# A change to a kernel

A Trainium2 kernel in raw Bass. Each change is traced through the code before it is run; then its result is given, and at the end why.

## The inputs

The reference program's inputs, by name, type and shape:

~~~text
L0_attn_x: float32 [8, 512, 128]
L0_attn_Wq: float32 [128, 128]
L0_attn_bq: float32 [128]
L0_attn_Wk: float32 [128, 128]
L0_attn_bk: float32 [128]
L0_attn_Wv: float32 [128, 128]
L0_attn_bv: float32 [128]
L0_attn_Wo: float32 [128, 128]
L0_attn_bo: float32 [128]
L0_ffn_W1: float32 [8, 128, 512]
L0_ffn_b1: float32 [8, 512]
L0_ffn_W2: float32 [8, 512, 128]
L0_ffn_b2: float32 [8, 128]
L0_ffn_Wr: float32 [128, 8]
L0_ffn_br: float32 [8]
L1_attn_Wq: float32 [128, 128]
L1_attn_Wk: float32 [128, 128]
L1_attn_Wv: float32 [128, 128]
L1_attn_Wo: float32 [128, 128]
L1_ffn_router_w: float32 [16, 128]
L1_ffn_router_b: float32 [16]
L1_ffn_w1: float32 [16, 128, 512]
L1_ffn_b1: float32 [16, 512]
L1_ffn_w2: float32 [16, 512, 128]
L1_ffn_b2: float32 [16, 128]
~~~

## The kernel

This version passes the check below. Parts that the changes do not touch are left out, as marked.

~~~python
from contextlib import ExitStack
import concourse.bass as bass
import numpy as np
from concourse import mybir
ALU = mybir.AluOpType
ACT = mybir.ActivationFunctionType
F32 = mybir.dt.float32
BF16 = mybir.dt.bfloat16
I32 = mybir.dt.int32
U32 = mybir.dt.uint32
AX_X = mybir.AxisListType.X
P = 128
D = 128
BATCHES, SEQ = 8, 512
TOKENS = BATCHES * SEQ
NT = TOKENS // P
GT = SEQ // P
NG = NT // GT
# ... lines 19 to 29 left out
assert CAPACITY == S1 * P and NG * E1 == P
PAIRS = 2 * TOKENS
REGION = TOKENS + S0 * P
PADDING = float(2 ** 20)
SPARE = MOE[0]["tiles"] * S0 * P - PAIRS
ROW = D + 1
WROW = FC * P + FC * D + FC + D
FFN0, ATTN, FFN1, LINATTN = range(4)
SUBLAYERS = [FFN0, ATTN, FFN0, FFN1, LINATTN, FFN1]
# ... lines 39 to 59 left out
BLOCKS = 20
FRONTS = 4
# ... lines 62 to 66 left out
assert SOON <= -(-(KNOWN * GT * P * 2 - E0 * (S0 * P - 1)) // (S0 * P))
def constant_layout():
    at, out = 0, {}
    for name, n in [("ident", P), ("before", P), ("ones", P), ("tokid", NT), ("eoff", E1),
# ... lines 71 to 73 left out
        out[name] = (at, n)
        at += n
    return out, at
def constants():
# ... lines 78 to 86 left out
    put("tokid", np.arange(NT)[None, :] * P + p[:, None])
    put("eoff", np.arange(E1))
    put("region", np.arange(E1) * REGION)
    put("spare", PAIRS + np.arange(BLOCKS)[None, :] * P + p[:, None])
# ... lines 91 to 107 left out
def weight_layout():
    at, out = 0, {}
    for name, n in WEIGHTS:
        out[name] = (at, n)
        at += n
    return out, at
def build(nc, x_in, cst_in, w_in, ex0_in, ex1_in, out):
# ... lines 115 to 118 left out
    with ctx:
        def sb(name, shape, dt=F32):
            return ctx.enter_context(nc.sbuf_tensor(name, shape, dt))
        def sem(name):
            return ctx.enter_context(nc.semaphore(name))
        X = sb("X", [P, NT, D])
        CST = sb("CST", [P, CN])
        WT = sb("WT", [P, WN])
        BST = sb("BST", [P, NT, 6])
        LN = sb("LN", [P, 12, NT])
        MEAN, RSTD = LN[:, 0, :], LN[:, 1, :]
        YC = sb("YC", [P, 2, 2, GT, D])
        GATE = sb("GATE", [P, 2, NT])
# ... lines 132 to 145 left out
        class Carver:
            def __init__(self):
                self.at = 0
            def __call__(self, shape, dt=F32, rows=P):
                n = int(np.prod(shape)) * (2 if dt == BF16 else 4)
                assert n % 4 == 0
                n //= 4
                assert self.at + n <= ARENA, (self.at, n)
                v = arena[0:rows, self.at:self.at + n]
                self.at += n
                if dt != F32:
                    v = v.bitcast(dt)
                names = "abcde"[:len(shape)]
                if len(shape) > 1:
                    v = v.rearrange(f"p ({' '.join(names)}) -> p {' '.join(names)}",
                                    **{k: s for k, s in zip(names[:-1], shape[:-1])})
                return v
        cv = Carver()
        LG = cv([GT, E1])
        TOP = cv([2, GT, 8])
        WHICH = cv([2, GT, 8], U32)
        WF = cv([GT, E1])
        OH = cv([2, GT, E1])
        PL = cv([2, GT, E1])
        MB = cv([2, GT, E1], BF16)
        SUM = cv([NG + 1, E1], BF16)
        SUMF = cv([E1])
        BEST = cv([2, NT])
        PICK = cv([2, NT])
        R1 = cv([20, NT])
        SLOT = cv([2, NT], U32)
        SEG = cv([E0 + NG * E0 + 1])
        SW = cv([5, NG * E0 + 1])
        SC = cv([4])
        ET = cv([1], I32)
        TS = cv([1], I32)
        CNT = cv([E0], I32)
        ET0 = cv([1], I32)
        TS0 = cv([1], I32)
        FULL = cv([E0])
        TAKEN = cv([E0])
        XRB = cv([2, 2, GT, ROW])
        RKB = cv([2, GT * E0])
        shared = cv.at
        XR = cv([2, NT, ROW])
        WE = cv([RING, WROW])
        XP = cv([XRING, MAIN, ROW])
        XPT = cv([PAIR, MAIN * P])
        HT = cv([PAIR, FC, MAIN * P])
        YS = cv([BLOCKS, D])
        ID = cv([BLOCKS], U32)
        KEY = cv([3, E1])
        LOWER = cv([E1, E1])
# ... lines 199 to 204 stand in the diff
        assert cv.at >= behind
        QH = cv([HI_RING, 2, SEQ], BF16)
        KH = cv([HI_RING, 2, SEQ], BF16)
        VA = cv([V_RING * GT, 2, 4, VPAIR])
        MX = cv([2, 4, GT])
        NMB = cv([2, 4 * GT], BF16)
        NMT = cv([8 * GT], BF16)
        OT = cv([SEQ])
        RD = cv([GT, 4, 2])
        AO = cv([GT, D])
        AT = cv([SEQ])
        QF = cv([2, SEQ])
        QT = cv([2, SEQ])
        QR = cv([2, SEQ])
        QP = cv([PARTS, 2, SEQ], BF16)
        cv = Carver()
        cv.at = behind
        LQM = cv([2, SEQ])
        LQE = cv([2, SEQ])
        LQF = cv([2, SEQ])
        LKM = cv([2, GT, D])
        LKE = cv([2, GT, D])
        LKF = cv([2, GT, D])
        LV = cv([2, GT, D + 1])
        BD = cv([2, D + HEADS])
        LRD = cv([2, GT, HEADS])
        LDN = cv([2, GT, HEADS])
        LAO = cv([2, GT, D])
        LAT = cv([2, SEQ])
        FILL = sb("FILL", [P, S1, ROW])
        ones_bf = sb("ones_bf", [P, P], BF16)
        before_bf = sb("before_bf", [P, P], BF16)
        BUFS = [nc.dram_tensor("dispatched0", (E0 * REGION + SPARE, ROW), F32).ap(),
                nc.dram_tensor("dispatched1", (E1 * REGION, ROW), F32).ap(),
                nc.dram_tensor("dispatched2", (E1 * REGION, ROW), F32).ap()]
        YK = nc.dram_tensor("expert_out", (PAIRS + BLOCKS * P, D), F32).ap()
        QKD = nc.dram_tensor("qk_products", (BATCHES, 2, PRODUCTS, P, SEQ), BF16).ap()
        s_rows = [sem(f"rows_in{c}") for c in range(max(XCHUNKS, XRING))]
        s_cst, s_wt = sem("cst_loaded"), sem("weights_loaded")
        s_zero, s_fill0 = sem("zeros_made"), sem("fill_rows_made")
        s_cleared, s_cleared2 = sem("scratch_cleared"), sem("second_scratch_cleared")
        s_dve, s_pool_chain = sem("dve_step"), sem("pool_step")
        s_xs, s_tr, s_xt = sem("xs_ready"), sem("xs_transposed"), sem("xt_ready")
        s_row = sem("rows_copied")
        s_batch = [sem(f"batch_dispatched{u}") for u in range(2)]
        s_stats, s_rk = sem("batch_stats_ready"), sem("ranks_copied")
        s_lg, s_lgc = sem("logits_done"), sem("logits_copied")
        s_gap, s_ex = sem("score_gap_ready"), sem("gap_exp_ready")
        s_id = sem("tile_ids_ready")
        s_sum = sem("choices_summed")
        s_mask, s_rank = sem("chosen_ready"), sem("ranks_done")
        s_counts, s_tiles, s_tails = sem("counts_done"), sem("tiles_ready"), sem("tails_cleared")
        s_sum1, s_counts1, s_late = sem("last_choices_summed"), sem("late_counts_done"), sem("late_tiles_ready")
        s_known, s_soon_counts, s_soon = sem("first_choices_summed"), sem("first_counts_done"), sem("first_tiles_ready")
        s_first = sem("first_rows_dispatched")
        s_slot, s_disp = sem("slots_ready"), sem("rows_dispatched")
        s_we = [sem(f"expert_in{r}") for r in range(RING)]
        s_xpt, s_xpc = sem("tile_transposed"), sem("tile_copied")
        s_h, s_g = sem("hidden_done"), sem("gelu_done")
        s_y, s_yc = sem("y_done"), sem("y_copied")
        s_yo = [sem(f"y_scattered{r}") for r in range(BLOCKS // S0)]
# ... lines 266 to 271 stand in the diff
        s_fn, s_fx, s_ft = sem("route_scale_ready"), sem("route_rows_ready"), sem("route_rows_turned")
        s_fc, s_wr, s_rope_in = sem("route_rows_copied"), sem("router_loaded"), sem("rope_loaded")
        s_st1, s_rs1 = sem("front_stats_ready"), sem("front_rstd_ready")
        s_xs2, s_tr2, s_xt2 = sem("batch_rows_ready"), sem("batch_rows_transposed"), sem("batch_rows_copied")
        s_av0 = sem("av_bank_cleared")
        s_v7, s_d7 = sem("last_variance_ready"), sem("last_deviation_ready")
        s_d0 = sem("first_deviation_ready")
        s_rot0, s_hi0, s_r10 = sem("first_half_roped"), sem("first_hi_half"), sem("first_rest1_half")
        s_mid0, s_lo0 = sem("first_mid_half"), sem("first_lo_half")
        s_va, s_fill = sem("v_copied"), sem("stack_filled")
        s_st = [sem(f"stack_in{r}") for r in range(QK_RING)]
        s_hi_in = [sem(f"upper_stack_in{r}") for r in range(HI_RING)]
        s_nmi = [sem(f"max_rows_in{r}") for r in range(QK_RING)]
        s_e, s_exp = sem("scores_done"), sem("exp_done")
        s_m, s_mr = sem("max_scores_done"), sem("max_done")
        s_nmt = sem("negmax_turned")
        s_av, s_ot = sem("av_done"), sem("av_copied")
        s_tp, s_td = sem("av_transposed"), sem("av_normalised")
        s_ap, s_at, s_op, s_od = sem("ao_transposed"), sem("at_copied"), sem("wo_done"), sem("residual_done")
        s_lq, s_lqe, s_lqf = sem("lin_q_done"), sem("lin_q_exp"), sem("lin_q_ready")
        s_lk, s_lke, s_lkf = sem("lin_kv_done"), sem("lin_k_exp"), sem("lin_k_ready")
        s_lv, s_kv, s_bd = sem("lin_v_ready"), sem("kv_done"), sem("kv_masked")
        s_ln, s_lao, s_la, s_lat = sem("lin_num_done"), sem("lin_out_ready"), sem("lin_out_t"), sem("lin_at_copied")
        s_lo2, s_lres = sem("lin_wo_done"), sem("lin_residual_done")
        s_l1v, s_l1d, s_l1x = sem("lin_variance_ready"), sem("lin_deviation_ready"), sem("lin_rows_ready")
        s_l1t, s_l1c = sem("lin_rows_turned"), sem("lin_rows_copied")
        s_l2v, s_l2d, s_l2x = sem("next_variance_ready"), sem("next_deviation_ready"), sem("next_rows_ready")
        s_l2t, s_l2c = sem("next_rows_turned"), sem("next_rows_copied")
        s_l1m, s_l2m = sem("lin_rows_centred"), sem("next_rows_centred")
        s_root, s_end = sem("last_roots_ready"), sem("last_deviations_ready")
        s_lmin, s_pl = sem("negative_part_ready"), sem("ranks_read")
        block = ctx.enter_context(nc.Block())
        def ffn_of(L):
            return sum(k in (FFN0, FFN1) for k in SUBLAYERS[:L])
        FFNS = [k for k in SUBLAYERS if k in (FFN0, FFN1)]
        def moe_of(f):
            return MOE[0 if FFNS[f] == FFN0 else 1]
        def first_kind(f):
            return sum(k == FFN0 for k in FFNS[:f])
        TILES0 = [sum(moe_of(j)["tiles"] for j in range(f)) for f in range(len(FFNS) + 1)]
        def expert_loads(f, tau):
            return sum(len(range(tau % RING, moe_of(j)["tiles"], RING)) for j in range(f)) + tau // RING + 1
        def row_loads(f, tau):
            before = sum(len(range(tau % XRING, moe_of(j)["tiles"], XRING)) for j in range(f))
# ... lines 316 to 328 left out
        def opens(L):
            return SUBLAYERS[L] == FFN1 and L + 1 < len(SUBLAYERS)
# ... lines 331 to 333 left out
        def sent_for(L):
            n = sum(k in (FFN0, FFN1) and not under_attention(j) for j, k in enumerate(SUBLAYERS[:L + 1]))
            return 16 * 2 * NT * n - 16 * 2 * GT * KNOWN
        def hidden_chunk(S, q):
            return bank(q, 0, S * P)
        def under_attention(L):
            return L > 0 and SUBLAYERS[L - 1] == ATTN
        def prepares(L):
            return SUBLAYERS[L] == FFN0 and L + 1 < len(SUBLAYERS) and SUBLAYERS[L + 1] == ATTN
        def combined_within(L):
            return NG - 2 if prepares(L) or carries(L) else 0
        def carries(L):
            return SUBLAYERS[L] == FFN0 and L + 1 < len(SUBLAYERS) and SUBLAYERS[L + 1] == FFN1
        def hidden_route(L):
            return L > 0
        def buffer_of(L):
            return BUFS[0 if SUBLAYERS[L] == FFN0 else sum(k == FFN1 for k in SUBLAYERS[:L + 1])]
        def tiles_to(b):
            return min(MOE[0]["tiles"], ((b + 1) * GT * P * 2 + E0 * (S0 * P - 1)) // (S0 * P))
        def rows0(L):
            return NG * sum(k in (ATTN, LINATTN) for k in SUBLAYERS[:L])
        def early_tiles(L):
            return SOON if L == 0 else BEGUN if under_attention(L) else 0
        def begin(L):
            return early_tiles(L) if under_attention(L) else 0
        def outputs_of(L, b):
            return max(tiles_to(b), early_tiles(L) + E0 - 1 if early_tiles(L) else 0)
        def start_of(L, b):
            if b >= NG - 2:
                return MOE[0]["tiles"] + 1 + 2 * (b - NG + 2)
            if carries(L):
                return max(tiles_to(b) + 4, early_tiles(L) + E0 + 3 + 2 * b)
            return max(tiles_to(b) + 6, early_tiles(L) + E0 + 4 + 2 * b)
        def place_of(L, b):
            return start_of(L, b) + 5
        def starting(L, c):
            return [b for b in range(NG) if start_of(L, b) == c]
        def early_starting(L, c):
            return [b for b in range(combined_within(L)) if start_of(L, b) == c]
        def placing(L, c):
            return [b for b in range(NG) if place_of(L, b) == c]
        def last_step(L):
            return place_of(L, NG - 1)
        FIRST = start_of(0, 0)
        def load_outputs(eng, L, b):
            f, u = ffn_of(L), b % 2
            src = YK[0:PAIRS, :].rearrange("(k t p) c -> p k t c", k=2, p=P)
            if f * NG + b >= 2:
# ... lines 382 to 387 stand in the diff
        def batch(n):
            return 0 <= n < NG
        class Chain:
            def __init__(self, eng, s):
                self.eng, self.s, self.n = eng, s, 0
            def __call__(self, ins):
                ins.then_inc(self.s, 1)
                self.n += 1
                self.eng.wait_ge(self.s, self.n)
            def many(self, *all_ins):
                for ins in all_ins:
                    ins.then_inc(self.s, 1)
                self.n += len(all_ins)
                self.eng.wait_ge(self.s, self.n)
        @block.sync
        def _(sp):
            xs, n = x_in.rearrange("(t p) d -> p t d", p=P), NT // XCHUNKS
            for c in range(XCHUNKS):
                sp.dma_start(X[:, n * c:n * c + n, :], xs[:, n * c:n * c + n, :]).then_inc(s_rows[c], 16)
                if c == 0:
                    rope = CL["rope_c"][0]
                    sp.dma_start(CST[:, 0:rope], cst_in[:, 0:rope]).then_inc(s_cst, 16)
                    sp.dma_start(WT[:, 0:ROUTER], w_in[:, 0:ROUTER]).then_inc(s_wr, 16)
            sp.dma_start(WT[:, ROUTER:WN], w_in[:, ROUTER:WN]).then_inc(s_wt, 16)
            sp.dma_start(CST[:, rope:CN], cst_in[:, rope:CN]).then_inc(s_rope_in, 16)
            def clear_experts(buf, e, s_done):
                sp.dma_start(buf[e * REGION:e * REGION + CAPACITY, :].rearrange("(p r) c -> p r c", p=P),
                             FILL[:, :, :]).then_inc(s_done, 16)
            sp.wait_ge(s_zero, 1)
            sp.wait_ge(s_fill0, 1)
            for e in range(E1):
                clear_experts(BUFS[1], e, s_cleared)
            for a in range(E0 * REGION, E0 * REGION + SPARE, S0 * P):
                sp.dma_start(BUFS[0][a:a + S0 * P, :].rearrange("(p r) c -> p r c", p=P),
                             FILL[:, 0:S0, :]).then_inc(s_cleared, 16)
            def fetch(L, b):
                load_outputs(sp, L, b)
            def outputs_landed(f, n):
                wait_outputs(sp, f, n)
            def store_queries(b, n):
                sp.dma_start(QKD[b, 0, PARTS * n:PARTS * n + PARTS].rearrange("a r t -> r a t"),
                             QP[:, :, 0, :]).then_inc(s_qd, 16)
            def store_keys(b, n):
                sp.dma_start(QKD[b, 1, PARTS * n:PARTS * n + PARTS].rearrange("a r t -> r a t"),
# ... lines 432 to 455 left out
            def moe(L):
                f = ffn_of(L)
                m, T0 = moe_of(f), TILES0[ffn_of(L)]
                S, tiles, ex = m["S"], m["tiles"], ex_in[SUBLAYERS[L] == FFN1]
# ... lines 460 to 498 left out
                elif soon:
                    for tau in range(RING):
                        expert_in(tau)
                    sp.wait_ge(s_first, 16 * 2 * GT * KNOWN)
                    for tau in range(XRING):
                        rows_in(tau)
                if S == S0:
                    sp.wait_ge(s_tiles, first_kind(f) + 1)
                    for e in range(E0 // 2):
                        end = sp.value_load(CNT[0:1, e:e + 1], min_val=e * REGION, max_val=e * REGION + TOKENS)
                        sp.dma_start(buf[bass.ds(end, S0 * P), :].rearrange("(p r) c -> p r c", p=P),
                                     FILL[:, 0:S0, :]).then_inc(s_tails, 16)
                if not soon:
                    for tau in range(RING):
                        expert_in(tau)
                ahead = soon + under_attention(L)
                for tau in range(RING, ahead):
                    sp.wait_ge(s_yc, T0 + tau - (RING - 1))
                    if not under_attention(L) and tau + XRING - RING < soon:
                        rows_in(tau + XRING - RING)
                    expert_in(tau)
                if S == S0:
                    sp.wait_ge(s_tails, 16 * E0 * (first_kind(f) + 1))
                if under_attention(L):
                    for u in range(2):
                        sp.wait_ge(s_batch[u], 16 * 2 * GT * (NG // 2))
                else:
                    sp.wait_ge(s_disp, sent_for(L))
                if f == 0:
                    sp.wait_ge(s_cleared, CLEARED)
                for tau in range(soon, XRING if not soon else ahead + XRING - RING):
                    rows_in(tau)
                for tau in range(max(ahead, RING), tiles):
                    sp.wait_ge(s_yc, T0 + tau - (RING - 1))
                    rows_in(tau + XRING - RING)
                    expert_in(tau)
                    if prepares(L):
                        first_stacks(tau)
                if prepares(L):
                    sp.wait_ge(s_fill, 2)
                    sp.wait_ge(s_qd, STORES)
                    load_stacks(0)
                if S == S0:
                    for b in (NG - 2, NG - 1):
                        outputs_landed(f, outputs_of(L, b))
                        fetch(L, b)
# ... lines 545 to 551 stand in the diff
            def attention(L):
                def max_rows(G):
                    r = G % QK_RING
                    sp.wait_ge(s_nmt, G + 1)
                    rows = QS[M_ROW:M_ROW + 2, r].rearrange("o h (a t) -> o (h a) t", t=P)
                    for n in range(BLOCKS32):
                        sp.dma_start(rows[:, :, 32 * n:32 * n + 32], NMT[32 * n:32 * n + 32, :]).then_inc(s_nmi[r], 16)
                def store(b):
                    sp.wait_ge(s_lo, b)
                    for n in range(PARTS):
                        store_queries(b, n)
                        store_keys(b, n)
                for G in range(-1, GROUPS):
                    b, g = G // 4, G % 4
                    if HI_RING <= G + 3 < GROUPS:
                        if g == 1:
                            sp.wait_ge(s_qd, STORES * (b + 2))
                        load_stacks(G + 3)
                    if 0 <= G + 1 < GROUPS:
                        max_rows(G + 1)
                    if 0 <= G < E1:
                        clear_experts(BUFS[2], G, s_cleared2)
                    if g == 0 and batch(b + 1):
                        store(b + 1)
            for L, kind in enumerate(SUBLAYERS):
                if kind in (FFN0, FFN1):
                    moe(L)
                elif kind == ATTN:
                    attention(L)
            sp.wait_ge(s_out, 16 * NG)
        @block.gpsimd
        def _(pool):
            nc.gpsimd.memset(FILL[:, :, 0:D], 0.0).then_inc(s_zero, 1)
            chain = Chain(pool, s_pool_chain)
            pool.wait_ge(s_zero, 1)
            pool.memset(FILL[:, :, D:D + 1], PADDING).then_inc(s_fill0, 1)
            pool.wait_ge(s_fill0, 1)
            chain(pool.memset(LN[:, 7, :], -0.5))
            def send(L, t, k):
                first = L == 0 and t < KNOWN * GT
                pool.indirect_dma_start(buffer_of(L), bass.IndirectOffsetOnAxis(ap=SLOT[:, k, t:t + 1], axis=0),
                                        XR[:, k, t, :], None).then_inc(s_first if first else s_disp, 16)
            def moe(L):
# ... lines 595 to 597 left out
                if L == 0:
                    for t in range(NT):
# ... lines 600 to 609 left out
                def scatter(tau):
                    r, at = tau % out_ring(f), tau % out_ring(f) * S
# ... lines 612 to 614 left out
                    for s in range(at, at + size(f, tau)):
                        pool.indirect_dma_start(YK, bass.IndirectOffsetOnAxis(ap=ID[:, s:s + 1], axis=0),
# ... lines 617 to 637 left out
                if carries(L):
                    for n in range(sent, 2 * NT):
                        send_next(n)
            def linear(L):
                f = ffn_of(L + 1)
                def deviation_of(b, s_in, s_out, n):
# ... lines 644 to 649 left out
                    pool.tensor_tensor(a[1], a[9], a[10], ALU.mult).then_inc(s_out, 1)
# ... lines 651 to 658 left out
                for i in range(NG + 2):
                    if batch(i - 2):
                        dispatch(i - 2, 0)
                    if batch(i + 2) and i + 2 >= FRONTS:
                        deviation_of(i + 2, s_l1v, s_l1d, i + 3 - FRONTS)
# ... lines 664 to 717 left out
            def route_rows(L, r):
# ... lines 719 to 724 left out
                for j in range(GT):
                    ins = pool.tensor_scalar(rows[:, 0, j, 0:D], X[:, t0 + j, :], MEAN[:, t0 + j:t0 + j + 1],
# ... lines 727 to 767 left out
            for L, kind in enumerate(SUBLAYERS):
                if kind in (FFN0, FFN1):
                    moe(L)
                elif kind == ATTN:
# ... lines 772 to 775 left out
        def _(act):
# ... lines 777 to 784 left out
            def open_key_part():
                for h in range(2):
                    ins = act.activation(LKM[:, 0, 2 * h:2 * h + 2], FIRST_KV[:, h, :, 0:D], ACT.Relu, scale=-1.0)
                ins.then_inc(s_lmin, 1)
            def front_single(b):
# ... lines 790 to 792 left out
                for j in range(GT):
                    t = b * GT + j
                    ins = act.activation(XS[:, b % 2, j, :], X[:, t, :], ACT.Identity,
                                         bias=LN[:, 8, t:t + 1], scale=RSTD[:, t:t + 1])
                ins.then_inc(s_l1x, 1)
            def scale_rows(b, z):
                act.wait_ge(s_fn, z + b + 1)
                for j in range(GT):
                    t = b * GT + j
                    ins = act.activation(XR[:, 0, t, 0:D], X[:, t, :], ACT.Identity,
                                         bias=LN[:, 8, t:t + 1], scale=RSTD[:, t:t + 1])
# ... lines 804 to 818 left out
            def tile_gelus(f, tau):
                T0, r, S = TILES0[f], tau % RING, size(f, tau)
                func = ACT.Gelu_apprx_tanh if FFNS[f] == FFN0 else ACT.Gelu
# ... lines 822 to 837 left out
            def moe(L):
# ... lines 839 to 852 left out
                def first_rows():
                    act.wait_ge(s_d0, 1)
                    for j in range(GT):
                        ins = act.activation(XS[:, 0, j, :], X[:, j, :], ACT.Identity,
                                             bias=LN[:, 8, j:j + 1], scale=RSTD[:, j:j + 1])
# ... lines 858 to 867 left out
                for c in range(begin(L), last_step(L) + 1 if carries(L) else tiles):
# ... lines 869 to 891 left out
                    for b in range(FRONTS):
                        if SUBLAYERS[L] == FFN1 and front_of(b) == c + 3:
# ... lines 894 to 905 left out
            def attention(L):
# ... lines 907 to 930 left out
                def exp(G, j, k):
# ... lines 932 to 934 left out
                    act.activation(PT[:, G % 2, j, k, :], bank(4 + k % 2),
                                   ACT.Exp, scale=float(1.0 / np.sqrt(HD))).then_inc(s_exp, 1)
# ... lines 937 to 987 left out
            def linear(L):
                f = ffn_of(L + 1)
                def centre(rows, b, s, s_mid, n):
                    act.wait_ge(s, n)
                    for j in range(GT):
                        t = b * GT + j
                        ins = act.activation(rows[:, j, 0:D], X[:, t, :], ACT.Identity, bias=LN[:, 8, t:t + 1])
                    ins.then_inc(s_mid, 1)
                def scale(rows, b, s_mid, s_in, s_out, n):
                    act.wait_ge(s_mid, n)
                    act.wait_ge(s_in, n)
                    for j in range(GT):
                        t = b * GT + j
                        ins = act.activation(rows[:, j, 0:D], rows[:, j, 0:D], ACT.Identity, scale=RSTD[:, t:t + 1])
                    ins.then_inc(s_out, 1)
                def front_centre(b):
                    if b >= FRONTS:
                        act.wait_ge(s_l1t, b - 1)
                        centre(XS[:, b % 2], b, s_l1v, s_l1m, b + 1 - FRONTS)
                def front_scale(b):
                    if b >= FRONTS:
                        scale(XS[:, b % 2], b, s_l1m, s_l1d, s_l1x, b + 1 - FRONTS)
                    elif b >= 2:
# ... lines 1011 to 1017 left out
                def negative_parts(b):
# ... lines 1019 to 1023 left out
                    act.activation(LQM[:, u], bank(1), ACT.Relu, scale=-1.0).then_inc(s_lmin, 1)
# ... lines 1025 to 1028 left out
                    act.activation(LKM[:, u], kv[:, :, 0:D], ACT.Relu, scale=-1.0).then_inc(s_lmin, 1)
                def exps(b):
                    u = b % 2
                    act.wait_ge(s_lmin, 2 * b + 2)
                    act.activation(LQE[:, u], LQM[:, u], ACT.Exp, scale=-1.0).then_inc(s_lqe, 1)
                    act.activation(LKE[:, u], LKM[:, u], ACT.Exp, scale=-1.0).then_inc(s_lke, 1)
# ... lines 1035 to 1043 left out
                def batch_scale(r):
# ... lines 1045 to 1047 left out
                    scale(XR[:, 0, r * GT:r * GT + GT], r, s_l2m, s_l2d, s_l2x, min(r + 1, ROOTS))
# ... lines 1049 to 1051 left out
                        act.wait_ge(s_lg, NG * f + r)
                    act.activation(XT[:, 1, :], bank(0), ACT.Copy).then_inc(s_l2c, 1)
                def second_rows(r):
                    act.wait_ge(s_l2x, r + 1)
                    act.activation(XR[:, 1, r * GT:r * GT + GT, 0:D], XR[:, 0, r * GT:r * GT + GT, 0:D], ACT.Copy)\
                       .then_inc(s_row, 1)
                def first_exps():
                    act.wait_ge(s_lmin, 1)
                    act.activation(LKE[:, 0], LKM[:, 0], ACT.Exp, scale=-1.0).then_inc(s_lke, 1)
                    act.wait_ge(s_lq, 1)
                    act.activation(LQM[:, 0], bank(1), ACT.Relu, scale=-1.0).then_inc(s_lmin, 1)
                    act.wait_ge(s_lmin, 2)
                    act.activation(LQE[:, 0], LQM[:, 0], ACT.Exp, scale=-1.0).then_inc(s_lqe, 1)
                first_exps()
                front_rows(1)
                for i in range(NG + 1):
                    if batch(i - 1):
                        if i - 1 >= ROOTS:
                            last_root(i - 1)
                        batch_centre(i - 1)
                    if batch(i + 1):
                        negative_parts(i + 1)
                    if batch(i - 1):
                        batch_scale(i - 1)
                    if batch(i + 1):
                        exps(i + 1)
                    if batch(i - 1):
                        batch_rows(i - 1)
                    if batch(i + 2):
                        front_centre(i + 2)
                    if batch(i):
                        out_rows(i)
                    if batch(i + 2):
                        front_scale(i + 2)
                    if batch(i - 1):
                        second_rows(i - 1)
                    if batch(i + 2):
                        front_rows(i + 2)
            for L, kind in enumerate(SUBLAYERS):
                if kind in (FFN0, FFN1):
                    moe(L)
                elif kind == ATTN:
                    attention(L)
                else:
# ... lines 1096 to 1101 stand in the diff
        def _(pe):
            pe.wait_ge(s_cst, 16)
            def rank_tokens(out, b, E, n):
                pe.wait_ge(s_mask, n)
                m_ = MB[:, b % 2].rearrange("p a b -> p (a b)")[:, 0:GT * E]
                pe.matmul(out, before_bf[:, :], m_, start=True, stop=False)
                for j in range(GT - 1):
                    pe.matmul(out[:, E * (j + 1):E * GT].rearrange("p (a b) -> p a b", b=E), ones_bf[:, :],
                              m_[:, E * j:E * j + E].unsqueeze(1).to_broadcast((P, GT - 1 - j, E)),
                              start=False, stop=False)
                pe.matmul(out.rearrange("p (a b) -> p a b", b=E), ones_bf[:, :],
                          SUM[:, b, 0:E].unsqueeze(1).to_broadcast((P, GT, E)), start=False, stop=True)\
                  .then_inc(s_rank, 1)
            def count_first(L, out):
                pe.wait_ge(s_known, first_kind(ffn_of(L)) + 1)
                pe.matmul(out.rearrange("p (a b) -> p a b", b=E0), ones_bf[:, :],
                          SUM[:, 1:KNOWN + 1, 0:E0], start=True, stop=True).then_inc(s_soon_counts, 1)
            def route(L):
                E = E0
                wr = wt("r0")
                def turn_rows(b):
                    pe.wait_ge(s_fx, b + 1)
                    if b >= 2:
                        pe.wait_ge(s_fc, b - 1)
                    for j in range(GT):
                        mm = pe.transpose(bank(b % 2, P * j, P * j + P), XR[:, 0, b * GT + j, 0:D], ident)
                    mm.then_inc(s_ft, 1)
                def logits(b):
                    u = b % 2
                    pe.wait_ge(s_fc, b + 1)
                    if b >= 2:
                        pe.wait_ge(s_lgc, b - 1)
                    for j in range(GT):
                        mm = pe.matmul(bank(2 + u, E * j, E * j + E), XT[:, u, P * j:P * j + P], wr,
                                       start=True, stop=True)
                    mm.then_inc(s_lg, 1)
                def ranks(b):
                    rank_tokens(bank(4 + b % 2, 0, GT * E), b, E, b + 1)
                turn_rows(0)
                pe.wait_ge(s_wr, 16)
                logits(0)
                ranks(0)
                turn_rows(1)
# ... lines 1145 to 1286 left out
            def attention(L):
# ... lines 1288 to 1318 left out
                def weigh(G, k):
                    q, o = G // 2, G % 2
                    if k == 0:
# ... lines 1322 to 1324 left out
                        elif o == 0:
# ... lines 1326 to 1560 left out
            for L, kind in enumerate(SUBLAYERS):
                if kind in (FFN0, FFN1):
                    moe(L)
                elif kind == ATTN:
# ... lines 1565 to 1568 left out
        def _(dve):
            chain = Chain(dve, s_dve)
            def group_stats(t0):
                for j in range(GT):
                    ins = dve.bn_stats(BST[:, bass.ds(t0 + j, 1), :].rearrange("p a b -> p (a b)"),
                                       X[:, bass.ds(t0 + j, 1), :].rearrange("p a b -> p (a b)"))
                return ins
            def gather(g, b, k):
                if k == 0:
                    dve.wait_ge(s_yin[b % 2], 32 * (NG // 2 * g + b // 2 + 1))
                for j in range(GT):
                    t = b * GT + j
                    ins = dve.scalar_tensor_tensor(out=X[:, t, :], in0=YC[:, b % 2, k, j, :],
                                                   scalar=GATE[:, k, t:t + 1], in1=X[:, t, :],
                                                   op0=ALU.mult, op1=ALU.add)
                if k == 0:
                    chain(ins)
                else:
                    ins.then_inc(s_comb, 1)
                    dve.wait_ge(s_comb, NG * g + b + 1)
# ... lines 1589 to 1653 left out
            def normalise(L, i, u, *waits):
                for s, n in waits:
                    dve.wait_ge(s, n)
                for j in range(GT):
                    t = i * (2 * GT) + (GT * u + j)
                    ins = dve.tensor_scalar(XS[:, u, j, :], X[:, bass.ds(t, 1), :].rearrange("p a b -> p (a b)"),
# ... lines 1660 to 1745 left out
            def route(L):
# ... lines 1747 to 1757 left out
                dve.tensor_copy(before_bf[:, :], cst("before"))
# ... lines 1759 to 1768 left out
                for b in range(NG):
# ... lines 1770 to 1773 left out
                    elif b == KNOWN - 1:
# ... lines 1775 to 1780 left out
                    elif b + 1 < NG:
# ... lines 1782 to 1819 left out
            def even_gates(f):
                gates = shares(f)
                for k in range(2):
                    chain(dve.tensor_scalar(GATE[:, k, :], gates[k], 0.5, None, ALU.mult))
            def moe(L):
# ... lines 1825 to 1836 left out
                elif E == E1:
# ... lines 1838 to 1846 left out
                    for k in range(2):
                        chain(dve.scalar_tensor_tensor(out=GATE[:, k, :], in0=r[17 + k], scalar=0.5, in1=r[15],
# ... lines 1849 to 1881 left out
                fronts = range(FRONTS if E == E1 else 0)
                tile_in(begin(L))
                tile_in(begin(L) + 1)
                for c in range(begin(L) + 1, last_step(L) + 1 if carries(L) else tiles + 1):
                    if c + 1 < tiles:
                        tile_in(c + 1)
                    for b in fronts:
                        if front_of(b) == c:
                            gather(f, b, 0)
                        if front_of(b) == c - 1 and L + 1 < len(SUBLAYERS):
                            moments(b)
                    if prepares(L):
                        for b in early_starting(L, c):
                            gather(f, b, 0)
                    if carries(L):
# ... lines 1897 to 1899 left out
                        for b in starting(L, c):
                            gather(f, b, 0)
# ... lines 1902 to 1904 left out
                        tile_out(c - 1)
                    if prepares(L):
                        for b in early_starting(L, c):
                            gather(f, b, 1)
                            group_stats(b * GT).then_inc(s_st1, 1)
                        if c == FIRST + 1:
                            dve.wait_ge(s_st1, 1)
                            chain.many(*[dve.bn_aggr(LN[:, 0:10:9, t], BST[:, t, :]) for t in range(GT)])
                            inverse_deviation(0, s_d0)
                        if c == FIRST + 4:
                            rope(0, 0)
                            rope(0, 1)
                        if c == FIRST + 5:
                            rope(0, 2)
                            rope(0, 3)
                            first_add(0)
                        if c == FIRST + 6:
                            values_front(0)
                        if c == FIRST + 7:
                            first_rest(0)
                            first_add(1)
                        if c == FIRST + 9:
                            first_low(0)
                            first_rest(1)
                        if c == FIRST + 11:
                            first_low(1)
                    if E == E1 and c == 3:
                        late_table()
                    for b in fronts:
                        if front_of(b) == c:
                            gather(f, b, 1)
                        if front_of(b) == c - 1 and L + 1 < len(SUBLAYERS):
                            inverse_deviation(b)
                    if carries(L):
                        for b in starting(L, c - 1):
                            inverse_deviation(b)
                        for b in starting(L, c - 4):
                            chosen_out(b, E1, n + b)
                            if b == NG - 1:
                                add_chosen(b, E1, n + b).then_inc(s_sum1, 1)
                            else:
                                chain(add_chosen(b, E1, n + b))
                        for b in starting(L, c):
# ... lines 1948 to 1957 stand in the diff
                    if k == 1:
                        group_stats(b * GT).then_inc(s_st1, 1)
                def norm_front(b):
                    normalise(L, b // 2, b % 2, (s_rs1, b))
                def maxima(G, j, w):
                    n = 2 * j + w
                    head, a = n // GT, n % GT
                    dve.wait_ge(s_m, 8 * G + n + 1)
                    dve.tensor_reduce(MX[:, G % 2, head:4:2, a],
                                      PS[:, 1024 * w:1024 * w + 1024].rearrange("p (a b) -> p a b", a=2),
                                      AX_X, ALU.max).then_inc(s_mr, 1)
                def negmax(G):
                    mx = MX[:, G % 2].rearrange("p a b -> p (a b)")
                    dve.wait_ge(s_mr, 8 * G + 8)
                    chain(dve.tensor_scalar(NMB[:, 0, :], mx, -1.0, None, ALU.mult))
                    chain(dve.scalar_tensor_tensor(out=NMB[:, 1, :], in0=mx, scalar=-1.0, in1=NMB[:, 0, :],
                                                   op0=ALU.mult, op1=ALU.subtract))
                    if G > 0:
                        dve.wait_ge(s_nmi[(G - 1) % QK_RING], 16 * BLOCKS32 * ((G - 1) // QK_RING + 1))
                    dve.transpose(NMT[:, :], NMB.rearrange("p k c -> p (k c)")).then_inc(s_nmt, 1)
                def normalised(q):
                    sums = bank(7).rearrange("p (a j w) -> p a j w", a=GT, j=4)[:, :, :, 0:VCOLS]\
                                  .rearrange("p a j (o r) -> p a j o r", o=2)
                    heads = AO.rearrange("p a (q o j d) -> p a j q o d", q=2, o=2, j=4)[:, :, :, q % 2]
                    dve.wait_ge(s_tp, q + 1)
                    chain(dve.reciprocal(RD[:, :, :, :], sums[:, :, :, :, HD]))
                    if q % 2 == 0 and q >= 2:
                        dve.wait_ge(s_ap, q // 2)
                    for o in range(2):
                        ins = dve.tensor_tensor(heads[:, :, :, o], sums[:, :, :, o, 0:HD],
                                                RD[:, :, :, o].unsqueeze(3).to_broadcast((P, GT, 4, HD)), ALU.mult)
                    ins.then_inc(s_td, 1)
                def residual(b):
                    dve.wait_ge(s_op, b + 1)
                    xb = X[:, b * GT:b * GT + GT, :]
                    dve.tensor_tensor(xb, bank(7).rearrange("p (a b) -> p a b", a=GT), xb, ALU.add)\
                       .then_inc(s_od, 1)
                    dve.wait_ge(s_od, b + 1)
                    chain(dve.tensor_tensor(xb, xb, wt("bo").unsqueeze(1).to_broadcast((P, GT, D)), ALU.add))
                    group_stats(b * GT).then_inc(s_stats, 1)
                def last_rows():
                    b, u = NG - 1, (NG - 1) % 2
                    a = [LN[:, k, b * GT:b * GT + GT] for k in range(12)]
# ... lines 2001 to 2010 left out
                    for j in range(GT):
                        t = b * GT + j
                        ins = dve.tensor_scalar(XRB[:, u, 0, j, 0:D], X[:, t, :], MEAN[:, t:t + 1], RSTD[:, t:t + 1],
# ... lines 2014 to 2084 left out
            def linear(L):
# ... lines 2086 to 2122 left out
                def residual(b):
                    xb = X[:, b * GT:b * GT + GT, :]
                    dve.wait_ge(s_lo2, b + 1)
                    dve.tensor_tensor(xb, bank(7).rearrange("p (a b) -> p a b", a=GT), xb, ALU.add)\
# ... lines 2127 to 2157 left out
                for i in range(NG + 1):
                    if batch(i):
                        by_head(i)
                    if batch(i + 2) and i + 2 >= FRONTS:
                        gather(f - 1, i + 2, 0)
                        gather(f - 1, i + 2, 1)
# ... lines 2164 to 2168 left out
                    if i == 0:
                        moments(FRONTS - 1)
                        inverse_deviation(FRONTS - 1)
# ... lines 2172 to 2179 left out
            for L, kind in enumerate(SUBLAYERS):
                if kind in (FFN0, FFN1):
                    moe(L)
                elif kind == ATTN:
# ... lines 2184 to 2235 left out
~~~

## The check

Each version is built for the chip and then run in the instruction-level simulator with its race detector on. The run must end, and the outputs must be finite and agree with the reference within bounds. A version can fail by a data race, a semaphore race, a deadlock, NaN or inf, wrong values, a read of memory that it has not written, or a refusal by the build. The simulator fills memory that was never written with NaN and refuses most reads of bytes that still belong to an earlier tile.

## Change 1, to the kernel above

~~~diff
--- before.py
+++ after.py
@@ -199,6 +199,10 @@
         behind = cv.at
         cv = Carver()
         cv.at = shared
+        YL = cv([NG - FRONTS, 2, GT, D])
+        assert cv.at <= shared + 2 * NT * ROW
+        cv = Carver()
+        cv.at = shared
         QS = cv([QK_RING, 4, SEQ], BF16)
         KS = cv([QK_RING, 4, SEQ], BF16)
         PT = cv([2, 4, GT, SEQ])
@@ -266,6 +270,8 @@
         s_yin = [sem(f"y_gathered{u}") for u in range(2)]
         s_comb = sem("group_combined")
         s_out = sem("out_stored")
+        s_lasts = [sem(f"last_y_gathered{n}") for n in range(2)]
+        s_weighed = sem("last_y_weighed")
         s_proj, s_rope, s_rot = sem("projected"), sem("rope_read"), sem("qk_roped")
         s_hi, s_r1, s_mid, s_lo = sem("hi_part"), sem("rest1"), sem("mid_part"), sem("lo_part")
         s_qd = sem("qk_parts_stored")
@@ -382,6 +388,11 @@
                 eng.wait_ge(s_comb, f * NG + b - 1)
             for k in range(2):
                 eng.dma_start(YC[:, u, k], src[:, k, b * GT:b * GT + GT, :]).then_inc(s_yin[u], 16)
+        def load_last(eng, b):
+            src = YK[0:PAIRS, :].rearrange("(k t p) c -> p k t c", k=2, p=P)
+            landed = s_lasts[b - (NG - 2)] if b >= NG - 2 else s_yin[b % 2]
+            for k in range(2):
+                eng.dma_start(YL[:, b - FRONTS, k], src[:, k, b * GT:b * GT + GT, :]).then_inc(landed, 16)
         def wait_outputs(eng, f, n):
             for r in range(out_ring(f)):
                 eng.wait_ge(s_yo[r], scattered0(f, r) + scattered(f, r, n))
@@ -545,7 +556,10 @@
                 else:
                     for b in range(FRONTS, NG):
                         outputs_landed(f, late_to(b))
-                        fetch(L, b)
+                        if L + 1 < len(SUBLAYERS):
+                            fetch(L, b)
+                        else:
+                            load_last(sp, b)
                 if prepares(L):
                     load_stacks(1)
                     load_stacks(2)
@@ -1096,6 +1110,18 @@
                     linear(L)
             res = out.rearrange("(t p) d -> p t d", p=P)
             for b in range(NG):
+                if b == NG - 1:
+                    act.wait_ge(s_lasts[1], 32)
+                    for k in range(2):
+                        for j in range(GT):
+                            t = b * GT + j
+                            ins = act.activation(YL[:, b - FRONTS, k, j, :], YL[:, b - FRONTS, k, j, :], ACT.Identity,
+                                                 scale=GATE[:, k, t:t + 1])
+                        ins.then_inc(s_weighed, 1)
+                    act.wait_ge(s_comb, NG * (len(FFNS) - 1) + b)
+                    act.dma_start(res[:, b * GT - GT:b * GT, :], X[:, b * GT - GT:b * GT, :]).then_inc(s_out, 16)
+                elif b == NG - 2:
+                    continue
                 act.wait_ge(s_comb, NG * (len(FFNS) - 1) + b + 1)
                 act.dma_start(res[:, b * GT:b * GT + GT, :], X[:, b * GT:b * GT + GT, :]).then_inc(s_out, 16)
         @block.tensor
@@ -1948,10 +1974,30 @@
                             gather(f, b, 1)
                         for b in placing(L, c):
                             place(b, E1, bank(5, 0, GT * E1), n + b)
+                def gather_last(b):
+                    if b == NG - 2:
+                        dve.wait_ge(s_lasts[0], 32)
+                    else:
+                        dve.wait_ge(s_yin[b % 2], 32 * (NG // 2 * f + b // 2 + 1))
+                    for k in range(2):
+                        for j in range(GT):
+                            t = b * GT + j
+                            ins = dve.scalar_tensor_tensor(out=X[:, t, :], in0=YL[:, b - FRONTS, k, j, :],
+                                                           scalar=GATE[:, k, t:t + 1], in1=X[:, t, :],
+                                                           op0=ALU.mult, op1=ALU.add)
+                        if k == 0:
+                            chain(ins)
+                    ins.then_inc(s_comb, 1)
+                def add_weighed(b):
+                    xb = X[:, b * GT:b * GT + GT, :]
+                    dve.wait_ge(s_weighed, 1)
+                    chain(dve.tensor_tensor(xb, YL[:, b - FRONTS, 0], xb, ALU.add))
+                    dve.wait_ge(s_weighed, 2)
+                    dve.tensor_tensor(xb, YL[:, b - FRONTS, 1], xb, ALU.add).then_inc(s_comb, 1)
                 if L == len(SUBLAYERS) - 1:
-                    for b in range(FRONTS, NG):
-                        gather(f, b, 0)
-                        gather(f, b, 1)
+                    for b in range(FRONTS, NG - 1):
+                        gather_last(b)
+                    add_weighed(NG - 1)
             def attention(L):
                 def combine_front(b, k):
                     gather(ffn_of(L - 1), b, k)
~~~

### Trace

1. The hunks in order.
- Arena: `YL = cv([NG - FRONTS, 2, GT, D])` at `shared`, with an assert, then the carver resets to `shared`.
- Semaphores: two `s_lasts` and `s_weighed`.
- `load_last`: DMAs YK to YL, incrementing `s_yin[b % 2]` for b = 4, 5 and `s_lasts[0]`, `s_lasts[1]` for b = 6, 7. It has no `s_comb` wait.
- SP `moe`: the last sublayer calls `load_last(sp, b)` in place of `fetch`.
- ACT tail: scales batch 7 in YL, and stores batch 6 inside the b = 7 trip.
- DVE: `gather_last` for b = 4, 5, 6, then `add_weighed(7)`.

2. Space and shape. YL is 4·2·4·128 = 4096 fp32 words per partition. XR is 2·32·129 = 8256 words and starts at `shared`, so the assert holds. The carver returns to `shared`, so later offsets and `behind` keep their values. One `YL[:, b - FRONTS, k]` is [128, 4, 128] with indices 0 to 3, the same shape as the YK slice `src[:, k, b*4:b*4+4, :]`. XR[:, 0] alone is 4128 words, so YL lies entirely inside the k = 0 half of XR. The new space costs nothing.

3. Does YL overwrite XR rows still in use? `send` reads `XR[:, k, t, :]` by indirect DMA and increments `s_disp`. In sublayer 5, SP runs `sp.wait_ge(s_disp, sent_for(L))` before its row loads. FFN sublayers up to 5 not under attention are 0, 3 and 5, so n = 3 and the value is 16·2·32·3 less the first-row share, which goes to `s_first`. This is the full total, so every read of XR by those sends has landed. The earlier PE transpose feeds the XT copy and logits that lead to the slots, and the ACT copy to XR[:, 1] increments `s_row`. Parts of that dispatch chain are left out. On the printed lines, the last use of XR precedes the SP wait, and `load_last` comes after the whole tile loop.

4. QS also overlies YL, but it belongs to attention at sublayer 1. XR itself was rewritten afterwards for sublayers 3 and 5, so that owner is gone. The linear buffers start at `behind`, above XR. XP and WE stand after XR, so tiles still in flight do not touch YL.

5. Reads of YL. For b = 4, DVE waits `s_yin[0]` at 32·(4f + 3), with f = 3: 480. Earlier FFNs supply 32·4·3 = 384; batches 0, 2 and 4 supply 96 more. That sum matches. For b = 5, `s_yin[1]` is also 480, from batches 1, 3 and 5. For b = 6, `s_lasts[0]` reaches 32 from two DMAs of 16. For b = 7, ACT waits `s_lasts[1]` at 32 from two DMAs. The Trainium skill's DMA page says a DMA's data has all landed only at the full 16, and that with two DMAs in flight on one semaphore a wait for the first one's count can pass before its data has landed; each wait on `s_lasts` is the full sum.

6. Can the increments of batch 4 satisfy the wait of batch 2, 32·(12 + 2) = 448 on `s_yin[0]`? The old `fetch(L, 4)` waited `s_comb >= f*NG + 3`, meaning batch 2 was combined; `load_last` does not. What remains is `outputs_landed(f, late_to(4))`. Tile output copies are made by DVE in `tile_out(c - 1)`, after `gather(f, b, 0)` at `front_of(b) == c` in the same trip. If the last tile named by `late_to(4)` is at or past `front_of(2) - 1`, its scatter cannot land until DVE has passed the batch 2 wait, and the order is closed through `s_yc`, the scatter and `s_yo`. The same holds for batch 5 against batch 3. The definitions of `late_to` and `front_of` are left out. The fronts must be combined within `range(..., tiles + 1)`, while batches 4 and up are left for after the loop, which is consistent with late counts near the last tile. Batches 6 and 7, which would race with 4 and 5 because nothing holds SP, have fresh semaphores. This place stays as residual risk.

7. YK reads. The `outputs_landed` call is still in front of each load, with the same argument. The dropped `s_comb` wait only protected YC slot reuse, and YL has a separate slot for each b.

8. `gather_last` for b = 4: k = 0 does four `scalar_tensor_tensor` ops, X = YL·GATE + X, then `chain(ins)` waits. k = 1 repeats on the same X rows and increments `s_comb`. The k = 1 read of X follows the chain wait. Batch 5 uses other X rows. Dropping the trailing wait on `s_comb` leaves no same-row dependency open. The DVE increments to `s_comb` come in order: 29, 30, 31.

9. ACT tail. Trips 0 to 5 wait for 25 to 30 and store. Trip 6 continues. Trip 7 waits `s_lasts[1]`, then runs four activations on `YL[:, 3, 0, j]` with `GATE[:, 0, 28 + j]`, the last incrementing `s_weighed` to 1; four more for k = 1 raise it to 2. The per-partition scale and in-place Identity are legal ACT operands in SBUF. GATE was written and chained by DVE before the combines whose `s_comb` value 30 ACT has already awaited. Then `s_comb >= 31` allows the batch 6 store of X[:, 24:28], and 32 allows X[:, 28:32]. The stores total eight, so `s_out` reaches 128 = `16 * NG`.

10. `add_weighed(7)`: DVE waits `s_weighed` 1, adds YL k = 0 into X, chains, waits 2, adds k = 1, and raises `s_comb` to 32. ACT writes `s_weighed` without needing batch 6, and DVE reaches this after batch 6 without needing ACT's stores. No cycle forms. The k = 0 add may overlap ACT's k = 1 scaling, which touches other bytes. The arithmetic is X + g0·y0 + g1·y1, equal to the old fused form apart from rounding.

11. Weighing. Memory reuse, counts, the reordered stores and the two-engine combination all close. The riskiest new access is the DMA into YL over XR, closed by `sp.wait_ge(s_disp, sent_for(L))`. The weaker point is the shared `s_yin` for batches 4 and 5, where `outputs_landed(f, late_to(b))` must order the loads after DVE's front gathers; if it did not, a semaphore race would be the first failure. The printed structure favours the order being present, so a pass is forecast.

Verdict before the run: it passes the check (chance of passing: 70 in 100).

### Result

The version failed with a semaphore race.

~~~text
SemaphoreRace: SP (I-4018) increments semaphore 165:y_gathered1 from 448 to 464 and is not ordered after DVE (I-22079)'s wait for it >= 448, which can be met by Activation (I-10293) (incremented it to 432), Activation (I-10294) (incremented it to 448) and also by Activation (I-10294) (incremented it to 448) and this update: on hardware the wait may pass after either.
~~~

## Trying a fix

Step 6 left this open. SP's increment 448 to 464 on `y_gathered1` is batch 5's load; DVE's wait for 448 is batch 3's, which Activation's increments meet. `outputs_landed` did not order them. Batches 4 and 5 get the dropped `s_comb` wait back; fresh semaphores would cost two more.

~~~diff
--- before.py
+++ after.py
@@ -560,4 +560,6 @@
                             fetch(L, b)
                         else:
+                            if b < NG - 2:
+                                sp.wait_ge(s_comb, f * NG + b - 1)
                             load_last(sp, b)
                 if prepares(L):
~~~

With f = 3, SP waits for 27 before batch 4 and 28 before batch 5. DVE raises those after its waits for batches 2 and 3 on the same semaphores, so both loads are ordered. The kernel before the change had the same waits, so no cycle is expected, and no semaphore or space is added. Batches 6 and 7 keep fresh semaphores. A hidden race between YL and XR, resting on left-out lines, remains the main risk. Chance of passing: 88 in 100.

The patched version passed the check.

The run confirms that the message is gone and that nothing else fails the check; the patched version was not run on a chip. The patch cures the fault. It gives up part of the overlap: SP again waits for batches 2 and 3 to be combined before it loads batches 4 and 5, and batches 6 and 7 come behind them in SP's order. The wait for 27 before batch 4 was not tested alone.

## Why change 1 failed

A wait for at least a count is safe from a later increment that could stand in for a counted one only if that increment is ordered after the wait, or after the increments that the wait counted. The Trainium skill's DMA page gives the reason: when two DMAs in flight share a semaphore, early engine completions of the later one can fill the earlier one's count. Before the change, `eng.wait_ge(s_comb, f * NG + b - 1)` in `load_outputs` kept these loads behind. On a chip whose timing allows the overlap, DVE could combine stale bytes of `YC` (not run).

The trace in hindsight. Step 6 raised the right question, for batch 5 against batch 3, and then leaned towards safety. It built an order from `outputs_landed(f, late_to(4))` through `s_yc` and the scatters, conditional on values it had not established, and step 11 turned that condition into "favours the order being present". The printed lines gave no such proof. They did show a shared `s_yin[b % 2]` and a loader without the `s_comb` wait.

Step 7 is false where it says "The dropped `s_comb` wait only protected YC slot reuse". The same wait also kept the increments of batches 4 and 5 behind DVE's waits for batches 2 and 3. Giving YL separate slots removed the first need and left the second, which the patched version meets with the restored wait.

Step 5 checked that 480 is the right total for batch 5. It did not ask who else could meet the wait before it. The fresh `s_lasts` for batches 6 and 7, noted in step 6, showed that such mixing had to be prevented.

To carry over. When a load moves to a fresh buffer and loses its slot-reuse wait but still increments a shared semaphore, check that each increment stays ordered after the consumer's previous wait on that semaphore, or after the increments that this wait counted. Separate data slots do not separate the counts.
